# Gather slot flow control of the edge stream moved from the sync engine's relay loop into the gpsimd gather loop

A Trainium2 kernel in raw Bass, reviewed for correctness before it was run.

## The reference

~~~python
import numpy as np
import jax
import jax.numpy as jnp
def _softmax(x, axis=-1):
    return jax.nn.softmax(x, axis=axis)
def _gelu(x):
    return jax.nn.gelu(x, approximate=True)
def _silu(x):
    return jax.nn.silu(x)
def _sigmoid(x):
    return jax.nn.sigmoid(x)
def _layernorm(x, axis=-1, eps=1e-05):
    m = jnp.mean(x, axis=axis, keepdims=True)
    v = jnp.var(x, axis=axis, keepdims=True)
    return (x - m) / jnp.sqrt(v + eps)
def _scatter_add(tgt, idx, src, axis=0):
    return tgt.at[idx].add(src)
def _segment_sum(src, seg, n):
    return jax.ops.segment_sum(src, seg, n)
kernel_name = 'mk_gnn_preln_d2_gnn_r16_8c8140'
def setup_inputs(seed: int=0):
    np.random.seed(seed)
    _w = jnp.asarray
    def _rec_inputs():
        import jax
        import jax.numpy as jnp
        _gk = jax.random.key(seed)
        x = -0.0003713 + 1 * jax.random.normal(jax.random.fold_in(_gk, 1), (6250, 128), jnp.float32)
        src = jax.random.randint(jax.random.fold_in(_gk, 2), (200000,), 0, 6250, jnp.int32)
        dst = jnp.minimum((6250 * jax.random.uniform(jax.random.fold_in(_gk, 3), (200000,)) ** 2.0).astype(jnp.int32), 99999)
        _o = jnp.argsort(dst, stable=True)
        src = src[_o]
        dst = dst[_o]
        edge_attr_16 = 0.000312547 + 1.00004 * jax.random.normal(jax.random.fold_in(_gk, 12), (200000, 16), jnp.float32)
        return (x, src, dst, edge_attr_16)
    x, src, dst, edge_attr_16 = _rec_inputs()
    def _L0_gnn_setup():
        import jax, jax.numpy as jnp
        import numpy as np
        import math
        N = 6250
        E = 62500
        D = 128
        ED = 16
        L = 5
        MID = 3
        ALPHA = 0.2
        THETA = 0.2
        NEG_SLOPE_ATT = 0.2
        def _gat_layer(x, src, dst, ea, W, We, a_src, a_dst, a_edge, b, n):
            h = x @ W
            e = ea @ We
            s = (h @ a_src)[src] + (h @ a_dst)[dst] + e @ a_edge
            s = jax.nn.leaky_relu(s, NEG_SLOPE_ATT)
            smax = jax.ops.segment_max(s, dst, num_segments=n)
            ex = jnp.exp(s - jax.lax.stop_gradient(smax)[dst])
            denom = jax.ops.segment_sum(ex, dst, num_segments=n)
            alpha = ex / denom[dst]
            out = jax.ops.segment_sum(h[src] * alpha[:, None], dst, num_segments=n)
            return out + b
        def _forward(x, edge_index, edge_attr, Ws, Wes, a_srcs, a_dsts, a_edges, biases, mid_ws):
            n = x.shape[0]
            src0, dst0 = (edge_index[0], edge_index[1])
            deg = jax.ops.segment_sum(jnp.ones_like(dst0, dtype=x.dtype), dst0, num_segments=n)
            loop_attr = jax.ops.segment_sum(edge_attr, dst0, num_segments=n) / jnp.clip(deg, 1.0)[:, None]
            loops = jnp.arange(n, dtype=src0.dtype)
            src = jnp.concatenate([src0, loops])
            dst = jnp.concatenate([dst0, loops])
            ea = jnp.concatenate([edge_attr, loop_attr], axis=0)
            x0 = _gat_layer(x, src, dst, ea, Ws[0], Wes[0], a_srcs[0], a_dsts[0], a_edges[0], biases[0], n)
            h = x0
            for i in range(MID):
                c = _gat_layer(h, src, dst, ea, Ws[i + 1], Wes[i + 1], a_srcs[i + 1], a_dsts[i + 1], a_edges[i + 1], biases[i + 1], n)
                beta = math.log(THETA / (i + 1) + 1.0)
                h = (1.0 - ALPHA) * c + ALPHA * x0
                h = (1.0 - beta) * h + beta * (h @ mid_ws[i])
                h = jax.nn.leaky_relu(h, 0.01)
            return _gat_layer(h, src, dst, ea, Ws[L - 1], Wes[L - 1], a_srcs[L - 1], a_dsts[L - 1], a_edges[L - 1], biases[L - 1], n)
        key = jax.random.key(seed)
        ks = jax.random.split(key, 10)
        s = 1.0 / np.sqrt(D)
        se = 1.0 / np.sqrt(ED)
        return {'x': jax.random.normal(ks[0], (N, D), jnp.float32), 'edge_index': jax.random.randint(ks[1], (2, E), 0, N, dtype=jnp.int64), 'edge_attr': jax.random.normal(ks[2], (E, ED), jnp.float32), 'Ws': jax.random.normal(ks[3], (L, D, D), jnp.float32) * s, 'Wes': jax.random.normal(ks[4], (L, ED, D), jnp.float32) * se, 'a_srcs': jax.random.normal(ks[5], (L, D), jnp.float32) * s, 'a_dsts': jax.random.normal(ks[6], (L, D), jnp.float32) * s, 'a_edges': jax.random.normal(ks[7], (L, D), jnp.float32) * s, 'biases': jnp.zeros((L, D), jnp.float32), 'mid_ws': jax.random.normal(ks[8], (MID, D, D), jnp.float32) * s}
    _L0_gnn_all = _L0_gnn_setup()
    _L0_gnn_in = {k: v for k, v in _L0_gnn_all.items() if k in ('Ws', 'Wes', 'a_srcs', 'a_dsts', 'a_edges', 'biases', 'mid_ws')}
    del _L0_gnn_all
    def _L1_gnn_setup():
        import jax, jax.numpy as jnp
        import numpy as np
        N, E, C = (6250, 100000, 128)
        EPS = 1e-05
        def _bn(x, g, b):
            mu = jnp.mean(x, axis=0)
            var = jnp.mean((x - mu) ** 2, axis=0)
            return g * (x - mu) * jax.lax.rsqrt(var + EPS) + b
        key = jax.random.key(seed)
        ks = jax.random.split(key, 8)
        s = 1.0 / np.sqrt(C)
        return {'h': jax.random.normal(ks[0], (N, C), jnp.float32), 'src': jax.random.randint(ks[1], (E,), 0, N, jnp.int32), 'dst': jax.random.randint(ks[2], (E,), 0, N, jnp.int32), 'theta_w': jax.random.normal(ks[3], (C, C), jnp.float32) * s, 'phi_w': jax.random.normal(ks[4], (C, C), jnp.float32) * s, 'fc1_w': jax.random.normal(ks[5], (C, C), jnp.float32) * s, 'bn0_g': jnp.ones((C,), jnp.float32), 'bn0_b': jnp.zeros((C,), jnp.float32), 'bn1_g': jnp.ones((C,), jnp.float32), 'bn1_b': jnp.zeros((C,), jnp.float32)}
    _L1_gnn_all = _L1_gnn_setup()
    _L1_gnn_in = {k: v for k, v in _L1_gnn_all.items() if k in ('theta_w', 'phi_w', 'fc1_w', 'bn0_g', 'bn0_b', 'bn1_g', 'bn1_b')}
    del _L1_gnn_all
    return {'x': x, 'src': src, 'dst': dst, 'edge_attr_16': edge_attr_16, 'L0_gnn_Ws': _L0_gnn_in['Ws'], 'L0_gnn_Wes': _L0_gnn_in['Wes'], 'L0_gnn_a_srcs': _L0_gnn_in['a_srcs'], 'L0_gnn_a_dsts': _L0_gnn_in['a_dsts'], 'L0_gnn_a_edges': _L0_gnn_in['a_edges'], 'L0_gnn_biases': _L0_gnn_in['biases'], 'L0_gnn_mid_ws': _L0_gnn_in['mid_ws'], 'L1_gnn_theta_w': _L1_gnn_in['theta_w'], 'L1_gnn_phi_w': _L1_gnn_in['phi_w'], 'L1_gnn_fc1_w': _L1_gnn_in['fc1_w'], 'L1_gnn_bn0_g': _L1_gnn_in['bn0_g'], 'L1_gnn_bn0_b': _L1_gnn_in['bn0_b'], 'L1_gnn_bn1_g': _L1_gnn_in['bn1_g'], 'L1_gnn_bn1_b': _L1_gnn_in['bn1_b']}
def reference(x, src, dst, edge_attr_16, L0_gnn_Ws, L0_gnn_Wes, L0_gnn_a_srcs, L0_gnn_a_dsts, L0_gnn_a_edges, L0_gnn_biases, L0_gnn_mid_ws, L1_gnn_theta_w, L1_gnn_phi_w, L1_gnn_fc1_w, L1_gnn_bn0_g, L1_gnn_bn0_b, L1_gnn_bn1_g, L1_gnn_bn1_b):
    import jax
    import jax.numpy as jnp
    def _L0_gnn_ref(x, edge_index, edge_attr, Ws, Wes, a_srcs, a_dsts, a_edges, biases, mid_ws):
        import jax, jax.numpy as jnp
        import numpy as np
        import math
        N = 6250
        E = 62500
        D = 128
        ED = 16
        L = 5
        MID = 3
        ALPHA = 0.2
        THETA = 0.2
        NEG_SLOPE_ATT = 0.2
        def _gat_layer(x, src, dst, ea, W, We, a_src, a_dst, a_edge, b, n):
            h = x @ W
            e = ea @ We
            s = (h @ a_src)[src] + (h @ a_dst)[dst] + e @ a_edge
            s = jax.nn.leaky_relu(s, NEG_SLOPE_ATT)
            smax = jax.ops.segment_max(s, dst, num_segments=n)
            ex = jnp.exp(s - jax.lax.stop_gradient(smax)[dst])
            denom = jax.ops.segment_sum(ex, dst, num_segments=n)
            alpha = ex / denom[dst]
            out = jax.ops.segment_sum(h[src] * alpha[:, None], dst, num_segments=n)
            return out + b
        def _forward(x, edge_index, edge_attr, Ws, Wes, a_srcs, a_dsts, a_edges, biases, mid_ws):
            n = x.shape[0]
            src0, dst0 = (edge_index[0], edge_index[1])
            deg = jax.ops.segment_sum(jnp.ones_like(dst0, dtype=x.dtype), dst0, num_segments=n)
            loop_attr = jax.ops.segment_sum(edge_attr, dst0, num_segments=n) / jnp.clip(deg, 1.0)[:, None]
            loops = jnp.arange(n, dtype=src0.dtype)
            src = jnp.concatenate([src0, loops])
            dst = jnp.concatenate([dst0, loops])
            ea = jnp.concatenate([edge_attr, loop_attr], axis=0)
            x0 = _gat_layer(x, src, dst, ea, Ws[0], Wes[0], a_srcs[0], a_dsts[0], a_edges[0], biases[0], n)
            h = x0
            for i in range(MID):
                c = _gat_layer(h, src, dst, ea, Ws[i + 1], Wes[i + 1], a_srcs[i + 1], a_dsts[i + 1], a_edges[i + 1], biases[i + 1], n)
                beta = math.log(THETA / (i + 1) + 1.0)
                h = (1.0 - ALPHA) * c + ALPHA * x0
                h = (1.0 - beta) * h + beta * (h @ mid_ws[i])
                h = jax.nn.leaky_relu(h, 0.01)
            return _gat_layer(h, src, dst, ea, Ws[L - 1], Wes[L - 1], a_srcs[L - 1], a_dsts[L - 1], a_edges[L - 1], biases[L - 1], n)
        return _forward(x, edge_index, edge_attr, Ws, Wes, a_srcs, a_dsts, a_edges, biases, mid_ws)
    def _L1_gnn_ref(h, src, dst, theta_w, phi_w, fc1_w, bn0_g, bn0_b, bn1_g, bn1_b):
        import jax, jax.numpy as jnp
        import numpy as np
        N, E, C = (6250, 100000, 128)
        EPS = 1e-05
        def _bn(x, g, b):
            mu = jnp.mean(x, axis=0)
            var = jnp.mean((x - mu) ** 2, axis=0)
            return g * (x - mu) * jax.lax.rsqrt(var + EPS) + b
        n = h.shape[0]
        x_src = h[src]
        x_dst = h[dst]
        e = (x_dst - x_src) @ theta_w.T + x_src @ phi_w.T
        e = jax.nn.relu(_bn(e, bn0_g, bn0_b))
        e = e @ fc1_w.T
        e = jax.nn.relu(_bn(e, bn1_g, bn1_b))
        agg = jax.ops.segment_sum(e, dst, num_segments=n)
        cnt = jax.ops.segment_sum(jnp.ones((e.shape[0],), e.dtype), dst, num_segments=n)
        x = agg / jnp.maximum(cnt, 1.0)[:, None]
        return jax.nn.relu(x + h)
    edge_index = jnp.stack([src, dst])
    h = jnp.maximum(_layernorm(x, axis=-1), 0.0)
    x = x + _L0_gnn_ref(h, edge_index, edge_attr_16, L0_gnn_Ws, L0_gnn_Wes, L0_gnn_a_srcs, L0_gnn_a_dsts, L0_gnn_a_edges, L0_gnn_biases, L0_gnn_mid_ws)
    h = jnp.maximum(_layernorm(x, axis=-1), 0.0)
    x = x + _L1_gnn_ref(h, src, dst, L1_gnn_theta_w, L1_gnn_phi_w, L1_gnn_fc1_w, L1_gnn_bn0_g, L1_gnn_bn0_b, L1_gnn_bn1_g, L1_gnn_bn1_b)
    return x
_drawn_inputs = setup_inputs
def setup_inputs(seed=0):
    import zlib
    import numpy as np
    out = dict(_drawn_inputs(seed))
    spreads = {'L0_gnn_biases': (0.0, 0.1),
     'L1_gnn_bn0_g': (1.0, 0.2),
     'L1_gnn_bn0_b': (0.0, 0.601),
     'L1_gnn_bn1_g': (1.0, 0.2),
     'L1_gnn_bn1_b': (0.0, 0.281)}
    factors = {'edge_attr_16': 8.0,
     'L0_gnn_Wes': 8.0,
     'L0_gnn_a_srcs': 8.0,
     'L0_gnn_a_dsts': 8.0,
     'L0_gnn_a_edges': 8.0,
     'L0_gnn_mid_ws': 6.345}
    for name, (base, spread) in spreads.items():
        noise = np.random.default_rng([zlib.crc32(name.encode()), seed]).standard_normal(out[name].shape)
        drawn = base * np.exp(spread * noise) if base else spread * noise
        out[name] = jnp.asarray(drawn.astype(out[name].dtype))
    for name, factor in factors.items():
        out[name] = (out[name] * factor).astype(out[name].dtype)
    return out
~~~

## The kernel before

This version passed the check below.

Parts that the change does not touch are left out, as marked.

~~~python
import math
from contextlib import ExitStack
import numpy as np
import concourse.bass as bass
from concourse import mybir
ALU = mybir.AluOpType
ACT = mybir.ActivationFunctionType
AX = mybir.AxisListType
F32 = mybir.dt.float32
BF16 = mybir.dt.bfloat16
I32 = mybir.dt.int32
U32 = mybir.dt.uint32
P = 128
G = 4
GE = G * P
RING = 16
TURN = 2 * RING
UN = 8
AHEAD = 16
BATCH_GROUPS = 4
NO_NODE = 1 << 14
BIG = 2.0 ** 100
NO_MAX = 1e20
ATT_SLOPE, OUT_SLOPE = 0.2, 0.01
ALPHA, THETA = 0.2, 0.2
EPS = 1e-5
# ... lines 27 to 33 left out
def at(i):
    return slice(i, i + 1) if isinstance(i, int) else bass.ds(i, 1)
def span(start, size):
    return slice(start, start + size) if isinstance(start, int) else bass.ds(start, size)
def past(i, n):
    return i >= n if isinstance(i, int) else True
def software_pipeline(eng, n, unroll, stages, begin=None):
    low, high = min(o for o, _ in stages), max(o for o, _ in stages)
    first = -(-(unroll - low) // unroll)
# ... lines 43 to 91 left out
def gnn_kernel(nc, x, src, dst, edge_attr_16, Ws, Wes, a_srcs, a_dsts, a_edges, biases, mid_ws,
               theta_w, phi_w, fc1_w, bn0_g, bn0_b, bn1_g, bn1_b, out):
    N, C = x.shape
    E = src.shape[0]
    ED = edge_attr_16.shape[1]
    L = Ws.shape[0]
    assert C == P and L == 5
    NB = -(-N // P)
    TAIL = N - (NB - 1) * P
    BATCH = 8
    NQ = -(-E // GE)
    LAST = E - (NQ - 1) * GE
    NG = -(-(NQ + NB - 1) // UN) * UN
    NGP = 4
    NR = NGP * P
    PREP = NG - NB + 1
    ROWS = 456
    NBATCH = NG // BATCH_GROUPS
    TILES = BATCH_GROUPS * G
    LOOK, VALUES, TURNED, ADDED = BATCH_GROUPS + 3, BATCH_GROUPS + 1, BATCH_GROUPS + 2, 2
    NTURN = -(-NQ // RING)
    USES = [len(range(k, NQ, RING)) for k in range(RING)]
    HALVES = [len(range(h, NTURN, 2)) for h in range(2)]
    QT = -(-NQ // NGP)
    EP = max(p for p in range(1, P + 1) if E % p == 0)
    ET = E // EP
    CH = 32
    CQ = 8
    NCH = NQ // CQ
    TC = P // ED
    HW = L + 1
# ... lines 123 to 125 left out
    TW = P + 3
    TABLE_PARTS = max(p for p in range(1, 9) if NB % p == 0)
    PB = NB // TABLE_PARTS
    LANE_BITS = 7
    QUAD_BITS = 9
    assert 1 << QUAD_BITS == GE and RING & (RING - 1) == 0
    betas = [math.log(THETA / (i + 1) + 1.0) for i in range(mid_ws.shape[0])]
    src_dram = nc.dram_tensor("sources_by_quad", [NTURN * RING * GE], I32, kind="Internal").ap()
    lane_dram = nc.dram_tensor("ends_by_lane", [E, 2], F32, kind="Internal").ap()
    lane_attr_dram = nc.dram_tensor("attributes_by_lane", [E, ED], F32, kind="Internal").ap()
    sorted_dram = nc.dram_tensor("ends_by_node", [E, 2], F32, kind="Internal").ap()
    sorted_attr_dram = nc.dram_tensor("attributes_by_node", [E, ED], F32, kind="Internal").ap()
    row_dram = nc.dram_tensor("group_table", [NR, 6], I32, kind="Internal").ap()
    done_dram = nc.dram_tensor("groups_done", [NR], I32, kind="Internal").ap()
    base_dram = nc.dram_tensor("group_bases", [NR], F32, kind="Internal").ap()
    fresh_dram = nc.dram_tensor("group_opens_quad", [NR], F32, kind="Internal").ap()
    order_dram = nc.dram_tensor("blocks_by_last_group", [NR], I32, kind="Internal").ap()
    tables = [nc.dram_tensor(f"node_table{i}", [NB * P, TW], F32, kind="Internal").ap() for i in range(2)]
    e0_dram = nc.dram_tensor("edge_features", [P, NQ * GE], F32, kind="Internal").ap()
# ... lines 145 to 147 left out
    with ctx:
        def sb(name, shape, dt=F32):
            return ctx.enter_context(nc.sbuf_tensor(name, shape, dt))
        def sem(name):
            return ctx.enter_context(nc.semaphore(name))
# ... lines 153 to 199 left out
        bank = [ctx.enter_context(nc.psum_tensor(f"bank{i}", [P, 512], F32)) for i in range(8)]
# ... lines 201 to 254 left out
        FLAGS_AT = NGP * GE
        PREV_AT = 2 * ET + 14 * P
# ... lines 257 to 384 left out
        rows_kept = sem("rows_kept")
        waited = {e: sem(f"waited_{e}") for e in ("dve", "pool", "sp", "act", "pe")}
        bn_act = sem("bn_act")
        bn_pe = sem("bn_pe")
# ... lines 389 to 404 left out
        out_stored = sem("out_stored")
        def stand_alone(eng, name):
            eng.sem_inc(waited[name], 1)
        IN_RANGE = "the tables' entries are counts of quads and blocks, clamped where they are made"
        def group_words(eng, r, low, high, waited_against=None):
# ... lines 410 to 412 left out
            return [nc.s_assert_within(w, min_val=0, max_val=n - 1,
                                       skip_runtime_bounds_check_because=None if i == waited_against else IN_RANGE)
                    for i, (w, n) in enumerate(zip(words, (NB, NQ, RING, NB, NB, RING)[low:high]))]
        def order_word(eng, j):
# ... lines 417 to 444 left out
        with nc.Block() as block:
# ... lines 446 to 455 left out
            @block.gpsimd
            def _(pool):
                c = Chain(pool, pool_chain)
                c.link(nc.gpsimd.memset(x0[:, NB - 1, :], 0.0))
# ... lines 460 to 559 left out
        LANDED = 16 * 3
# ... lines 561 to 581 left out
        CHUNKS, KEY_LOADS = ET // CH, 5
        SCATTERS = 32 * CH
        PASS_LINKS = 7 + 3 * P
# ... lines 585 to 609 left out
        def make_slots(dve, n):
# ... lines 611 to 618 left out
            with dve.Fori(0, P) as b:
                Chain(dve, slot_count, b + n * P).link(
                    nc.vector.tensor_scalar(out=hit_f, in0=keys_f, scalar1=lane_row[0:EP, at(b)], scalar2=None,
                                            op0=ALU.is_equal, op1=ALU.add, accum_out=bin_count[0:EP, at(b)]))
                stand_alone(dve, "dve")
            dve.wait_ge(slot_counted, n + 1)
            c.link(nc.vector.tensor_copy(bin_total, bank[6][:, P:2 * P]))
# ... lines 626 to 629 left out
            with dve.Fori(0, P) as b:
# ... lines 631 to 633 left out
                c.link(nc.vector.tensor_tensor_scan(run_f, hit_i, hit_i, bin_starts[0:EP, at(b)], ALU.add, ALU.bypass))
                stand_alone(dve, "dve")
                c.link(nc.vector.copy_predicated(slot_f, hit_i, run_f))
                stand_alone(dve, "dve")
            def place(i, k, turn):
                if past(i, 2):
                    dve.wait_ge(scattered[k], SCATTERS * (turn + n * (CHUNKS // 2)))
                    stand_alone(dve, "dve")
                nc.vector.tensor_copy(slot_ring[:, k, :], slot_f[:, span(i * CH, CH)]).then_inc(chunk_made, 1)
            software_pipeline(dve, CHUNKS, 2, [(0, place)])
        def count_slots(pe, n):
            pe.wait_ge(slot_count, (n + 1) * P)
            nc.tensor.matmul(bank[6][:, 0:P], before[0:EP, :], bin_count[0:EP, :], start=True, stop=True)
            nc.tensor.matmul(bank[6][:, P:2 * P], ones[0:EP, :], bin_count[0:EP, :], start=True, stop=True)\
                .then_inc(slot_counted, 1)
        def scatter_all(pool, n):
            _, _, _, ends_to, attributes_to = by_pass[n]
            def scatter(i, k, turn):
                pool.wait_ge(chunk_made, i + (n * CHUNKS + 1))
                pool.wait_ge(chunk_landed[k], LANDED * (turn + (n * (CHUNKS // 2) + 1)))
                stand_alone(pool, "pool")
                for t in range(CH):
                    nc.gpsimd.indirect_dma_start(
                        ends_to, bass.IndirectOffsetOnAxis(ap=slot_ring[:, k, t:t + 1], axis=0),
                        chunk[:, k, t, :], None).then_inc(scattered[k], 16)
                    nc.gpsimd.indirect_dma_start(
                        attributes_to, bass.IndirectOffsetOnAxis(ap=slot_ring[:, k, t:t + 1], axis=0),
                        chunk_attr[:, k, t, :], None).then_inc(scattered[k], 16)
            software_pipeline(pool, CHUNKS, 2, [(0, scatter)])
            for k in range(2):
                pool.wait_ge(scattered[k], SCATTERS * (CHUNKS // 2) * (n + 1))
            pool.sem_inc(all_scattered, 1)
        with nc.Block() as block:
            @block.sync
            def _(sp):
                unordered = sp.value_load(flag[0:1, 0:1], min_val=0, max_val=1)
                with sp.If(unordered == 0):
                    load_quad_dst(sp, dst, False)
# ... lines 672 to 679 left out
            def _(dve):
                unordered = dve.value_load(flag[0:1, 0:1], min_val=0, max_val=1)
                with dve.If(unordered == 1):
                    for n in range(2):
                        make_slots(dve, n)
            @block.tensor
            def _(pe):
                unordered = pe.value_load(flag[0:1, 0:1], min_val=0, max_val=1)
                with pe.If(unordered == 1):
                    for n in range(2):
                        count_slots(pe, n)
            @block.gpsimd
            def _(pool):
                unordered = pool.value_load(flag[0:1, 0:1], min_val=0, max_val=1)
                with pool.If(unordered == 1):
                    for n in range(2):
                        scatter_all(pool, n)
        hp, hp_t, part, own = (node_ring[:, i, :, :] for i in range(4))
        def prepare_rows(block, call, sources, turned, weights, evacuate, table):
# ... lines 699 to 701 left out
            def _(sp):
                to, of = table
                for part_no in range(TABLE_PARTS):
                    blocks = slice(part_no * PB, (part_no + 1) * PB)
                    sp.wait_ge(rows_copied, n0 + (part_no + 1) * PB)
                    stand_alone(sp, "sp")
                    sp.dma_start(to[:, blocks, :], of[:, blocks, :]).then_inc(table_stored, 16)
                sp.wait_ge(table_stored, 16 * TABLE_PARTS * (call + 1))
                stand_alone(sp, "sp")
            @block.vector
            def _(dve):
                software_pipeline(dve, NB, 2, sources(dve))
            @block.tensor
            def _(pe):
# ... lines 716 to 720 left out
                def project(i, k, turn):
# ... lines 722 to 724 left out
                    nc.tensor.matmul(bank[4 + k][:, 0:width], hp_t[:, k, :], weights, start=True, stop=True)\
                        .then_inc(rows_made, 1)
                software_pipeline(pe, NB, 2, [(0, turn_rows), (-1, project)])
            @block.scalar
            def _(act):
# ... lines 730 to 734 left out
                def copy_rows(i, k, turn):
                    act.wait_ge(rows_made, n0 + i + 1)
                    evacuate(i, bank[4 + k][:, 0:width]).then_inc(rows_copied, 1)
                software_pipeline(act, NB, 2, [(0, copy_turned), (-1, copy_rows)])
        LN_LINKS = 8
        def normalise(block, call, rows_in):
# ... lines 741 to 749 left out
                c.link(nc.vector.tensor_add(ln_mv[:, :, 0], mean_e, mean_o))
                c.link(nc.vector.tensor_sub(half_gap, mean_e, mean_o))
                c.link(nc.vector.tensor_scalar(out=ln_mv[:, :, 0], in0=ln_mv[:, :, 0], scalar1=0.5, scalar2=None,
                                               op0=ALU.mult))
                c.link(nc.vector.tensor_mul(half_gap, half_gap, half_gap))
                c.link(nc.vector.tensor_add(sq_e, sq_e, sq_o))
                c.link(nc.vector.scalar_tensor_tensor(out=sq_e, in0=half_gap, scalar=C / 4.0, in1=sq_e,
                                                      op0=ALU.mult, op1=ALU.add))
                dve.wait_ge(ln_act, call + 1)
                c.link(nc.vector.reciprocal(ln_mv[:, :, 1], ln_stat[:, :, 3]))
                c.link(nc.vector.tensor_mul(ln_mv[:, :, 1], ln_mv[:, :, 1], real_rows[:, :]))
            @block.scalar
            def _(act):
                act.wait_ge(ln_chain, call * LN_LINKS + 6)
                nc.scalar.activation(ln_stat[:, :, 3], ln_stat[:, :, 2], ACT.Sqrt, bias=eps_col[:, :], scale=1.0 / C)\
                    .then_inc(ln_act, 1)
        def block_of(t, b):
            return t[:, at(b), :].rearrange("p a c -> p (a c)")
        def rows_of(t, b):
            return t[:, at(b), 1:P + 1].rearrange("p a c -> p (a c)")
        def norm_rows(call):
            def sources(dve):
                def make(i, k, turn):
                    if past(i, 2):
                        dve.wait_ge(src_transposed, call * NB + i - 1)
                    nc.vector.tensor_scalar(out=hp[:, k, :], in0=block_of(x0, i), scalar1=ln_mv[:, at(i), 0],
                                            scalar2=ln_mv[:, at(i), 1], op0=ALU.subtract, op1=ALU.mult)\
                        .then_inc(src_made, 1)
                return [(0, make)]
            return sources
        def relu_turned(to, of):
            return nc.scalar.activation(to, of, ACT.Relu)
        def biased_turned(to, of):
            return nc.scalar.activation(to, of, ACT.Identity, bias=bias_cols[:, 0:1])
        def to_hx(i, product):
            return nc.scalar.activation(hx[:, at(i), 1:TW].rearrange("p a c -> p (a c)"), product, ACT.Copy)
        def to_acc(i, product):
            return nc.scalar.activation(acc[:, at(i), 1:TW].rearrange("p a c -> p (a c)"), product, ACT.Copy)
        hx_table = (tab_blocks[0], hx)
        acc_table = (tab_blocks[1][:, :, 1:TW], acc[:, :, 1:TW])
        def load_first_turns(sp):
            for half in range(2):
                sp.dma_start(idx[:, half, :, :], idx_turns[half], allow_slow_non_contiguous=True).then_inc(idx_landed[half], 16)
        def open_stream(sp):
            load_first_turns(sp)
            sp.sem_inc(slots_open, RING)
        def stream_rows(block, layer):
            q0 = layer * NQ
            @block.sync
            def _(sp):
                def load_idx(i, k, turn):
                    if k % RING == 0 and past(i, TURN):
                        half = k // RING
                        sp.dma_start(idx[:, half, :, :], idx_turns[at(turn * 2 + half)].rearrange("t p s q -> (t p) s q"),
                                     allow_slow_non_contiguous=True)\
                            .then_inc(idx_landed[half], 16)
                def relay(i, k, turn):
                    s = k % RING
                    sp.wait_ge(rows_landed[s], 16 * G * (layer * USES[s] + turn * 2 + (k // RING + 1)))
                    sp.sem_inc(quads_ready, 1)
                def open_slot(i, k, turn):
                    if past(i, RING):
                        groups = sp.value_load(done_of[0:1, at(i - RING)], min_val=1, max_val=NG)
                        sp.wait_ge(slot_free, groups + layer * NG)
                        sp.sem_inc(slots_open, 1)
                software_pipeline(sp, NQ, TURN, [(12, load_idx), (0, relay), (6, open_slot)])
                if 1 <= layer < L:
                    load_first_turns(sp)
                    sp.wait_ge(slot_free, (layer + 1) * NG)
                    sp.sem_inc(slots_open, RING)
                if layer == L - 1:
                    sp.dma_start(fresh_of, fresh_dram.rearrange("(a g) -> a g", a=1)[:, 0:NG].broadcast_to([P, NG]))\
                        .then_inc(fresh_landed, 16)
                    for part_no in range(TABLE_PARTS):
                        blocks_of = slice(part_no * PB, (part_no + 1) * PB)
                        sp.wait_ge(v_scaled, part_no + 1)
                        sp.dma_start(tab_blocks[L % 2][:, blocks_of, 1:P + 1], acc[:, blocks_of, 1:P + 1])\
                            .then_inc(table_stored, 16)
            @block.gpsimd
            def _(pool):
                if layer == L:
                    pool.wait_ge(table_stored, 16 * TABLE_PARTS * 3)
                elif layer > 1:
                    pool.wait_ge(rows_stored, 16 * NB * (layer - 1))
                def gather(i, k, turn):
                    half, s = k // RING, k % RING
                    if s == 0:
                        pool.wait_ge(idx_landed[half], 16 * (layer * HALVES[half] + turn + 1))
                    pool.wait_ge(slots_open, q0 + i + 1)
                    stand_alone(pool, "pool")
                    for q in range(G):
                        nc.gpsimd.indirect_dma_start(
                            rows[:, s, q * TW:(q + 1) * TW], None, tables[layer % 2],
                            bass.IndirectOffsetOnAxis(ap=idx[:, half, s, q:q + 1].bitcast(U32), axis=0))\
                            .then_inc(rows_landed[s], 16)
                software_pipeline(pool, NQ, TURN, [(0, gather)])
        def words_of(slot, word):
            return rows[:, at(slot), :].rearrange("p a (q w) -> p (a q) w", w=TW)[:, :, word]
        def quad_dst(quad):
            return dst_of[:, at(quad), :].rearrange("p a (q b) -> p (a q) b", b=1).broadcast_to([P, G, P])
        def base_of(i):
            return group_base[:, at(i)]
        lanes_by_tile = lane_row[:, :].rearrange("p (a c) -> p a c", a=1).broadcast_to([P, G, P])
        START_LINKS = 9
        TILE_LINKS, CARRY_LINKS, SHIFT_LINKS = 4, 8, 11
        SCAN_LINKS = TILE_LINKS + CARRY_LINKS + SHIFT_LINKS
        WEIGHTS_AT = TILE_LINKS + CARRY_LINKS + 6
        NORM_LINKS = 3
        def attend(block, layer):
            g0 = layer * NG
            q0 = layer * NQ
            b0 = layer * NBATCH
            first, last = layer == 0, layer == L - 1
            state = hx if first else acc
            room = first_scratch if first else scratch
            n0, m0 = (layer + 1) * NB, (layer - 1) * NB
            start0 = layer * START_LINKS
            PIECES = 8 if first else 3
            stream_rows(block, layer)
            def again(i, n):
                return not first or past(i, n)
            def groups(*stages):
                return [(offset, stage, 0, NG) for offset, stage in stages]
            def blocks(*stages):
                return [(offset, stage, PREP, PREP + NB) for offset, stage in stages]
            def place_of(k):
                return (k // BATCH_GROUPS) % 2, (k % BATCH_GROUPS) * G
            turned_bank = [bank[r][:, 0:GE // 2].bitcast(BF16) for r in range(2)]
            turned_logit, turned_keep = bank[2][0:TILES, P:2 * P], bank[2][0:TILES, 2 * P:3 * P]
            spread_ends = bank[2][0:TILES, 3 * P:3 * P + 4 * TILES]
            turned_top = bank[2][:, 0:TILES]
            values = [bank[r][:, 0:TILES * 6] for r in (3, 7)]
            tail, head, inner, begins = (room.ends[:, i, :] for i in range(4))
            carry, back = room.carried[:, 0, :], room.carried[:, 1, :]
            @block.vector
            def _(dve):
                c = Chain(dve, start_chain, start0)
                logit, pair, rest = small[:, 2, :], small[:, 3:5, :], small[:, 5:7, :]
                if first:
# ... lines 889 to 892 left out
                    c.link(nc.vector.memset(acc[:, :, :], 0.0))
                else:
                    dve.wait_ge(rows_copied, n0)
                    c.link(nc.vector.tensor_add(logit, acc[:, :, P + 1], acc[:, :, P + 2]))
# ... lines 897 to 901 left out
                if not first:
# ... lines 903 to 905 left out
                    nc.vector.memset(acc[:, :, 0], 1.0)
                else:
                    dve.sem_inc(start_chain, 2)
                    c.n += 2
                pieces = room.block_values.rearrange("p b (a w) -> p w a b", w=3)
# ... lines 911 to 913 left out
                c.link(nc.vector.tensor_sub(pieces[:, 2], rest, pieces[:, 1]))
                stand_alone(dve, "dve")
                now = {}
                def step_words(s):
                    return group_words(dve, s + LOOK, 1, 4, waited_against=0)
                def fetch(s):
                    if isinstance(s, int) and s + LOOK >= ROWS:
                        return
                    now["quad"], now["slot"], now["late_block"] = now.pop("next", None) or step_words(s)
                    if last and isinstance(s, int) and s == PREP:
                        dve.wait_ge(x_landed, 64)
                        bias_blocks = bias_last[:, :].rearrange("p (a c) -> p a c", a=1).broadcast_to([P, NB, P])
                        nc.vector.tensor_add(x0[:, :, :], x0[:, :, :], bias_blocks).then_inc(last_bias, 1)
                        dve.wait_ge(last_bias, 1)
                def make_mask(i, k, b):
                    if again(i, AHEAD):
                        dve.wait_ge(slot_free, g0 + i - (AHEAD - 1))
                    nc.vector.scalar_tensor_tensor(out=mask[:, k, :].rearrange("p (q c) -> p q c", c=P),
                                                   in0=lanes_by_tile, scalar=base_of(i), in1=quad_dst(now["quad"]),
# ... lines 933 to 935 left out
                def add_terms(i, k, b):
                    quad, slot = now["quad"], now["slot"]
                    r, t = place_of(k)
                    dve.wait_ge(quads_ready, quad + (q0 + 1))
                    of_edges = terms[:, at(quad), :, layer:HW:L - layer].rearrange("p a q w -> p (a q) w")
                    nc.vector.tensor_add(room.edge[:, r, t:t + G, :],
                                         rows[:, at(slot), :].rearrange("p a (q w) -> p (a q) w", w=TW)[:, :, P + 1:P + 3],
                                         of_edges).then_inc(edges_made, 1)
                def top_by_tile(i, k, b):
# ... lines 945 to 948 left out
                    c.link(nc.vector.tensor_copy(room.keep[:, 0:P], turned_keep))
                    nc.vector.tensor_reduce(room.inner, room.keep[:, 1:P], AX.X, ALU.min)
                    c.link(nc.vector.tensor_tensor_scan(room.ahead, room.keep[:, 0:P], turned_logit, -BIG,
                                                        ALU.min, ALU.max))
                    c.link(nc.vector.tensor_tensor_scan(room.back, room.keep[:, P:0:-1], room.ahead[:, ::-1], -BIG,
                                                        ALU.min, ALU.max))
                    c.link(nc.vector.tensor_copy(carry[:, 0:1], carry[:, TILES:TILES + 1]))
                def top_by_batch(i, k, b):
# ... lines 957 to 960 left out
                    c.link(nc.vector.tensor_copy(room.ends.rearrange("p a t -> p (a t)"), spread_ends))
                    nc.vector.tensor_tensor(out=room.through, in0=inner, in1=begins, op=ALU.min)
                    c.link(nc.vector.tensor_tensor(out=room.through_back[:, 0:TILES - 1], in0=inner[:, 0:TILES - 1],
                                                   in1=begins[:, 1:TILES], op=ALU.min))
                    nc.vector.tensor_tensor_scan(carry[:, 1:TILES + 1], room.through, tail, carry[:, 0:1],
                                                 ALU.min, ALU.max)
                    c.link(nc.vector.tensor_tensor_scan(room.back_row, room.through_back[:, ::-1], head[:, ::-1], -BIG,
                                                        ALU.min, ALU.max))
                    c.link(nc.vector.tensor_tensor(out=back[:, 0:TILES - 1], in0=room.back_row[:, TILES - 2::-1],
                                                   in1=begins[:, 1:TILES], op=ALU.min))
                    own_tile = ident[0:TILES, 0:TILES].rearrange("p (a t) -> p a t", a=1).broadcast_to([TILES, 2, TILES])
                    c.link(nc.vector.tensor_mul(room.own, room.carried[:, :, 0:TILES], own_tile))
                    c.link(nc.vector.reduce_sum(room.into, room.own, AX.X))
                    c.link(nc.vector.tensor_tensor_scan(room.ahead, room.keep[:, 0:P], turned_logit, room.into[:, 0:1],
                                                        ALU.min, ALU.max))
                    c.link(nc.vector.tensor_tensor_scan(room.tile_top[:, ::-1], room.keep[:, P:0:-1],
                                                        room.ahead[:, ::-1], room.into[:, 1:2], ALU.min, ALU.max))
                def shift_edges(i, k, b):
                    if k % BATCH_GROUPS:
# ... lines 980 to 984 left out
                    edge_logit, top_logit = room.logit[:, 0, :], room.logit[:, 1, :]
                    n = 2 if first else 1
                    dve.wait_ge(values_spread, g0 + i + BATCH_GROUPS)
                    dve.wait_ge(tops_turned, b0 + b + 1)
# ... lines 989 to 992 left out
                    c.link(nc.vector.scalar_tensor_tensor(out=room.begun, in0=carry[0:1, 0:1], scalar=edge[0:1, 0, 1:2],
                                                          in1=dst_value[0:1, 0:1], op0=ALU.min, op1=ALU.add))
                    nc.vector.memset(edge[0:1, 0, 1:2], -BIG)
                    nc.vector.scalar_tensor_tensor(out=room.logit, in0=room.logit, scalar=ATT_SLOPE, in1=room.logit,
# ... lines 997 to 1008 left out
                    c.link(nc.vector.scalar_tensor_tensor(out=room.change[:, 0, :], in0=edge[:, :, 1], scalar=0.0,
                                                          in1=room.fall, op0=ALU.min, op1=ALU.max))
                    pieces = room.parts[:, r, :, :].rearrange("p t w -> p w t")
                    piece = [pieces[:, w:w + 3 * n - 2:3] for w in range(3)]
# ... lines 1013 to 1017 left out
                def add_change(i, k, b):
                    changed = bank[4 + (k + 1) % 2][:, 3 * P:]
                    if again(i, 1):
                        dve.wait_ge(slot_free, g0 + i)
                    dve.wait_ge(change_summed, g0 + i + 1)
                    if first:
# ... lines 1024 to 1029 left out
                def accumulate(i, k, b):
                    late = now["late_block"]
                    dve.wait_ge(rescale_made, g0 + i + 1)
                    dve.wait_ge(slot_free, g0 + i + 1)
                    dve.wait_ge(change_summed, g0 + (min(i + 2, NG) if isinstance(i, int) else i + 2))
                    if again(i, 1):
                        dve.wait_ge(acc_added, (2 if first else 1) * i if first else NG * (layer + 1) + i)
                    of_block = acc[:, at(late), 0:P + 1].rearrange("p a c -> p (a c)")
                    if first:
# ... lines 1039 to 1051 left out
                def invert_weight(i, k, b):
                    now["whole_block"] = order_word(dve, i - PREP)
                    dve.wait_ge(acc_added, NG * (layer + 1) + i)
                    stand_alone(dve, "dve")
                    nc.vector.reciprocal(share[:, k % 2, :], acc[:, at(now["whole_block"]), 0]).then_inc(share_made, 1)
# ... lines 1057 to 1123 left out
            def _(pe):
# ... lines 1125 to 1176 left out
                def sum_change(i, k, b):
# ... lines 1178 to 1182 left out
                    elif not first:
                        pe.wait_ge(acc_added, NG * (layer + 1) + i - 2)
                    if again(i, 2):
                        pe.wait_ge(change_added, g0 + i - 1)
# ... lines 1187 to 1190 left out
                def weigh(i, k, b):
# ... lines 1192 to 1198 left out
                    elif not first:
                        pe.wait_ge(acc_added, NG * (layer + 1) + i - 1)
                    if again(i, 1):
                        pe.wait_ge(change_added, g0 + i)
# ... lines 1203 to 1207 left out
                    for q in range(G):
                        ins = nc.tensor.matmul(bank[4 + r][:, 0:P + 1], room.weighted[:, r, q * P:(q + 1) * P],
                                               rows[:, at(slot), q * TW:q * TW + P + 1].rearrange("p a w -> p (a w)"),
                                               start=(q == 0), stop=(q == G - 1))
                    ins.then_inc(slot_free, 1)
                turned_at, mixed_at, product_at = bank[6][:, 0:P], bank[6][:, P:2 * P], bank[6][:, 2 * P:4 * P]
                def turn_rows(i, k, b):
# ... lines 1215 to 1227 left out
                def project(i, k, b):
                    j = i - PREP
                    pe.wait_ge(src_copied, n0 + (min(j + 2, NB) if isinstance(i, int) else j + 2))
                    pe.wait_ge(rows_copied, n0 + j)
                    if last:
# ... lines 1233 to 1249 left out
            def _(act):
# ... lines 1251 to 1256 left out
                def weigh_mask(i, k, b):
# ... lines 1258 to 1260 left out
                    if again(i, 2):
                        act.wait_ge(slot_free, g0 + i - 1)
                    for q in range(G):
                        ins = nc.scalar.activation(room.weighted[:, k % 2, q * P:(q + 1) * P], mask[:, k, q * P:(q + 1) * P],
# ... lines 1265 to 1276 left out
                def hot_lanes(i, k, b):
                    if past(i, 2):
                        act.wait_ge(slot_free, g0 + i - 1)
                    nc.scalar.activation(hot[:, k % 2, :], mask[:, k, :], ACT.Copy).then_inc(lanes_hot, 1)
                def copy_turned(i, k, b):
# ... lines 1282 to 1367 left out
        FIRST_LOADS, COUNT_AT, CHUNK_LOADS = 8, 32, 40
        START_BANKS = (4, 5, 7, 0)
        N_CHUNKS = NCH + 1
# ... lines 1371 to 1376 left out
        with nc.Block() as block:
# ... lines 1378 to 1386 left out
            def _(sp):
# ... lines 1388 to 1397 left out
                sp.dma_start(group_rows[:, :, :], row_dram[0:ROWS, :].rearrange("(a g) w -> a g w", a=1))\
                    .then_inc(tables_loaded, 16)
                sp.dma_start(done_of[:, :], done_dram[0:NQ].rearrange("(a g) -> a g", a=1)).then_inc(tables_loaded, 16)
                sp.dma_start(group_base[:, :], base_dram.rearrange("(a g) -> a g", a=1)[:, 0:NG].broadcast_to([P, NG]))\
                    .then_inc(tables_loaded, 16)
                load_attributes_of(sp, range(CHUNK_LOADS, N_CHUNKS))
                sp.wait_ge(tables_loaded, 48)
                sp.wait_ge(summed, 2)
                sp.dma_start(order_dram.rearrange("(p j) -> p j", j=NGP), order_i[:, :]).then_inc(order_loaded, 16)
# ... lines 1407 to 1409 left out
            @block.gpsimd
            def _(pool):
                pool.wait_ge(table_stored, 16 * TABLE_PARTS)
            @block.tensor
            def _(pe):
# ... lines 1415 to 1431 left out
                def turn_attributes(i, k, turn):
                    r = k % 2
                    pe.wait_ge(attr_landed[k], 16 * (turn + 1) + (32 if i == NCH else 0) if isinstance(i, int)
                               else 16 * (turn + 1))
                    if past(i, 2):
# ... lines 1437 to 1489 left out
            def _(dve):
# ... lines 1491 to 1570 left out
                nc.vector.tensor_copy(order_i[:, :], shared).then_inc(summed, 1)
                dve.wait_ge(tables_loaded, 48)
                dve.wait_ge(dst_copied, 2 * NGP)
                dve.wait_ge(terms_copied, N_CHUNKS)
            attend(block, 0)
        MERGE_LINKS = 9
# ... lines 1577 to 1603 left out
        def scale_sums(block, layer):
            @block.gpsimd
            def _(pool):
                def scale(i, k, turn):
                    if past(i, 2):
                        pool.wait_ge(own_made, layer * NB + i - 1)
                        stand_alone(pool, "pool")
                    nc.gpsimd.tensor_mul(part[:, k, :], rows_of(acc, i), from_acc[:, at(i)].broadcast_to([P, P]))\
# ... lines 1612 to 1652 left out
        with nc.Block() as block:
# ... lines 1654 to 1657 left out
            def _(act):
# ... lines 1659 to 1666 left out
                def place_rows(i, k, turn):
                    act.wait_ge(quads_ready, now["quad"] + (q0 + 1))
                    if past(i, 4):
                        act.wait_ge(feat_summed, i - 3)
# ... lines 1671 to 1673 left out
                    nc.scalar.activation(rows_st[:, k % 4, :].rearrange("p (q c) -> p q c", q=G),
                                         rows[:, at(now["slot"]), :].rearrange("p a (q w) -> p (a q) w", w=TW)[:, :, 1:P + 1],
                                         ACT.Identity, scale=fresh_of[:, at(i)]).then_inc(slot_free, 1)
                def place_u(i, k, turn):
                    if past(i, 2):
# ... lines 1679 to 1682 left out
                def store(i, k, turn):
# ... lines 1684 to 1687 left out
                    stand_alone(act, "act")
                    act.dma_start(e0_dram[:, span(quad * GE, GE)], feat[:, k % 4, :]).then_inc(feat_stored, 16)
                software_pipeline(act, NG, UN, [(2, place_rows), (0, place_u), (-2, store)], fetch)
                act.wait_ge(feat_stored, 16 * NG)
            @block.tensor
            def _(pe):
                def spread_lanes(i, k, turn):
                    r = k % 2
                    pe.wait_ge(slot_free, g0 + i + 1)
                    if past(i, 2):
                        pe.wait_ge(hot_made, i - 1)
# ... lines 1699 to 1754 left out
        FILL = NQ * GE / E
# ... lines 1756 to 1786 left out
        with nc.Block() as block:
            @block.sync
            def _(sp):
                def load(i, k, turn):
                    if past(i, 8):
                        sp.wait_ge(relu_made, i - 7)
                    sp.dma_start(feat_in[:, k, :], e0_dram[:, span(i * GE, GE)]).then_inc(feat_landed[k], 16)
                software_pipeline(sp, NQ, BATCH, [(0, load)])
            @block.scalar
# ... lines 1796 to 1823 left out
        EMPTY = (NQ * GE - E) / E
# ... lines 1825 to 1864 left out
        with nc.Block() as block:
            @block.gpsimd
            def _(pool):
                software_pipeline(pool, NG, BATCH, [(0, hots(nc.gpsimd, pool, "pool", range(2, G), c_hot_late))])
            @block.sync
            def _(sp):
                def load(i, k, turn):
                    quad = group_word(sp, i, 1, NQ)
                    if past(i, 8):
                        sp.wait_ge(c_relu, i - 7)
                    sp.dma_start(feat_in[:, k, :], e0_dram[:, span(quad * GE, GE)]).then_inc(feat_landed[k], 16)
                software_pipeline(sp, NG, BATCH, [(0, load)])
            @block.scalar
# ... lines 1878 to 1971 left out
_INS = ['x', 'src', 'dst', 'edge_attr_16', 'L0_gnn_Ws', 'L0_gnn_Wes', 'L0_gnn_a_srcs', 'L0_gnn_a_dsts',
        'L0_gnn_a_edges', 'L0_gnn_biases', 'L0_gnn_mid_ws', 'L1_gnn_theta_w', 'L1_gnn_phi_w', 'L1_gnn_fc1_w',
        'L1_gnn_bn0_g', 'L1_gnn_bn0_b', 'L1_gnn_bn1_g', 'L1_gnn_bn1_b']
def kernel(**inputs):
# ... lines 1976 to 1979 left out
    for name in _INS:
        a = np.ascontiguousarray(inputs[name])
        arrays[f"in_{name}"] = a
        args.append(nc.dram_tensor(f"in_{name}", a.shape, mybir.dt.from_np(a.dtype), kind="ExternalInput").ap())
    shape = tuple(inputs['x'].shape)
    out = nc.dram_tensor("out", shape, F32, kind="ExternalOutput").ap()
# ... lines 1986 to 1989 left out
~~~

## The change

The ring of 16 row slots used to be reopened by the sync engine, which read `done_of`, waited on `slot_free` and passed the news to gpsimd through `slots_open`. The change lets gpsimd make that check itself: it loads four `done_of` entries at a time and waits on `slot_free` directly before it refills a slot. `slots_open` shrinks to one increment per layer, which still says that the first ring of slots is ready. This takes a semaphore hop and a register load per quad off the sync engine, so that it only loads indices and relays landed rows.

~~~diff
--- before.py
+++ after.py
@@ -791,9 +791,9 @@
             for half in range(2):
                 sp.dma_start(idx[:, half, :, :], idx_turns[half], allow_slow_non_contiguous=True).then_inc(idx_landed[half], 16)
         def open_stream(sp):
             load_first_turns(sp)
-            sp.sem_inc(slots_open, RING)
+            sp.sem_inc(slots_open, 1)
         def stream_rows(block, layer):
             q0 = layer * NQ
             @block.sync
             def _(sp):
@@ -806,18 +806,13 @@
                 def relay(i, k, turn):
                     s = k % RING
                     sp.wait_ge(rows_landed[s], 16 * G * (layer * USES[s] + turn * 2 + (k // RING + 1)))
                     sp.sem_inc(quads_ready, 1)
-                def open_slot(i, k, turn):
-                    if past(i, RING):
-                        groups = sp.value_load(done_of[0:1, at(i - RING)], min_val=1, max_val=NG)
-                        sp.wait_ge(slot_free, groups + layer * NG)
-                        sp.sem_inc(slots_open, 1)
-                software_pipeline(sp, NQ, TURN, [(12, load_idx), (0, relay), (6, open_slot)])
+                software_pipeline(sp, NQ, TURN, [(12, load_idx), (0, relay)])
                 if 1 <= layer < L:
                     load_first_turns(sp)
                     sp.wait_ge(slot_free, (layer + 1) * NG)
-                    sp.sem_inc(slots_open, RING)
+                    sp.sem_inc(slots_open, 1)
                 if layer == L - 1:
                     sp.dma_start(fresh_of, fresh_dram.rearrange("(a g) -> a g", a=1)[:, 0:NG].broadcast_to([P, NG]))\
                         .then_inc(fresh_landed, 16)
                     for part_no in range(TABLE_PARTS):
@@ -830,14 +825,25 @@
                 if layer == L:
                     pool.wait_ge(table_stored, 16 * TABLE_PARTS * 3)
                 elif layer > 1:
                     pool.wait_ge(rows_stored, 16 * NB * (layer - 1))
+                now = {}
                 def gather(i, k, turn):
                     half, s = k // RING, k % RING
                     if s == 0:
                         pool.wait_ge(idx_landed[half], 16 * (layer * HALVES[half] + turn + 1))
-                    pool.wait_ge(slots_open, q0 + i + 1)
-                    stand_alone(pool, "pool")
+                    if isinstance(i, int) and i == 0:
+                        pool.wait_ge(slots_open, layer + 1)
+                        stand_alone(pool, "pool")
+                    if layer == 0 and isinstance(i, int) and i == RING:
+                        pool.wait_ge(tables_loaded, 48)
+                    if past(i, RING):
+                        if k % G == 0:
+                            _, now["done"] = nc.values_load_multi_w_load_instructions(
+                                done_of[0:1, span(i - RING, min(G, NQ - i) if isinstance(i, int) else G)],
+                                engines=(pool.engine,), min_val=1, max_val=NG)
+                        pool.wait_ge(slot_free, now["done"][k % G] + layer * NG)
+                        stand_alone(pool, "pool")
                     for q in range(G):
                         nc.gpsimd.indirect_dma_start(
                             rows[:, s, q * TW:(q + 1) * TW], None, tables[layer % 2],
                             bass.IndirectOffsetOnAxis(ap=idx[:, half, s, q:q + 1].bitcast(U32), axis=0))\
~~~

## The check

The check is the build for the chip, then a run in the instruction-level simulator with its race detector on. The run must end, and the outputs must be finite and agree with the reference within bounds. The ways it can end:

A. it passes
B. a data race: two accesses to the same memory (SBUF, PSUM or DRAM) that nothing orders, a PSUM bank conflict among them
C. a semaphore race: a wait that different increments can meet, or an increment or clear that is not ordered with a wait and can change what the wait sees
D. deadlock or hang: instructions wait on each other for ever, whether the build finds the cycle, the simulator stops, or the run times out
E. NaN or inf turns up in an output or on the way
F. wrong values: finite, but they differ from the reference by more than the check allows
G. a read of memory that was never written or still holds another tile's data, or an access out of bounds
H. the build refuses the kernel: no space, an operand or instruction that the hardware rules do not allow, or a check of the builder such as low-precision accumulation
I. the chip stops the program with an error

## The review, before the run

Sizes: E = 200000 and GE = 512, so NQ = 391. NB = 49, NG = 440, RING = 16, TURN = 32, and layers run 0 to 5.

**`slots_open` counts.** Gpsimd now waits `slots_open >= layer + 1`, once, at `i == 0`.
- In the old code layer l needed l·391 + 16 to finish its first ring. Each layer gave 375 from `open_slot`, and every other opening gave 16, so exactly l + 1 openings preceded layer l.
- Those openings are `open_stream` and the tail `if 1 <= layer < L`. That tail serves layers 2 to 5, so `open_stream` must serve layers 0 and 1; its calls are not shown.
- Each opening is now worth 1, so the count is l + 1 when layer l starts.
- The next increment comes after `sp.wait_ge(slot_free, (layer + 1) * NG)`. That is after every gather of the layer, so it cannot meet the wait early.

**Refilling `rows[:, s]`.** Gather i overwrites the slot of quad i − 16.
- Gpsimd waits `slot_free >= done[i-16] + layer*NG`, the same condition the sync engine used.
- `slot_free` rises once per group, in order: by PE's `weigh` in layers 0 to 4, and by ACT's `place_rows` in layer 5.
- DVE's read in `add_terms` precedes `weigh`, as it did before. The sync hop added no protection for readers.

**`rows_landed[s]`.** The increments of the next use must follow the relay's wait for this use. The path is relay wait, `quads_ready`, `add_terms` (or `place_rows`), `weigh`, `slot_free`, gpsimd, new DMA. It holds without `slots_open`.

**`idx` reuse.** `load_idx(i)` runs at sync step i − 12, after `relay(i-13)`. The half it overwrites served quads i − 32 to i − 17, all landed by then. This never relied on `open_slot`. `load_first_turns` at the end of a layer follows all 391 relays.

**`done_of` on gpsimd.** This is a new reader of a DMA-written buffer.
- In layer 0, gpsimd waits `tables_loaded >= 48` at `i == RING`. Three loads of 16 make 48, so none can be missing.
- The pipeline has offset 0 and unroll 32, so `first` = 1. Steps 0 to 31 are Python integers, and the test `isinstance(i, int) and i == RING` does fire.
- Later layers inherit this by program order.
- The old sync loop also read `done_of` only after that count, so the wait adds no dependency.

**Batches of four.** Loads happen at `k % G == 0`.
- The prologue first needs a value at i = 16, where k = 16.
- The loop starts at k = 0 and so does the tail at i = 384.
- The tail loads `min(4, 7)` = 4 entries from 368, then `min(4, 3)` = 3 from 372. The last index is 374, below 391.
- `now["done"][k % G]` is therefore never stale or out of range. The table is static, so reading it early is harmless.

**Deadlock.** Gpsimd blocks in order on the same groups as before. The groups counted by `done[i-16]` look about seven groups ahead, well inside 16 slots. The relay no longer blocks on `slot_free`, which removes a dependency. `load_idx(i)` needs only relays up to i − 13, already issued when gpsimd reaches gather i.

**Sync pipeline shape.** Removing the offset-6 stage leaves low = 0 and high = 12, so the peeled steps are unchanged.

**DRAM tables.** The `table_stored` and `rows_stored` waits are kept before the first gather. Layer 1 keeps its order through sync's `table_stored` wait in `prepare_rows` and the end of that block.

**Builder.** Gpsimd already uses `value_load` and waits on run-time values such as `i + (n * CHUNKS + 1)`. The operand is a [1, 4] row on one partition, and four live registers are modest. Values are checked to 1..NG, as before. Numerics are untouched.

**Least trusted place.** The `values_load_multi_w_load_instructions` call with a dynamic four-wide slice on gpsimd, together with the unseen callers of `open_stream`. Neither gives a concrete failure.

Chances: A 88%, B 3%, C 2%, D 3%, E 0.5%, F 1%, G 1%, H 1%, I 0.5%.

Forecast: A

## The result

The version passed the check. It also gave the right result on a Trainium2 chip.

## An earlier try

An earlier version of this change read memory that it had not written, or went out of bounds:

~~~text
RuntimeError: Attempt to read data for sbuf tensor done_of (id: 36) accessed memory that's uninitialized
~~~

From that version to this one:

~~~diff
--- before.py
+++ after.py
@@ -828,18 +828,20 @@
                     pool.wait_ge(rows_stored, 16 * NB * (layer - 1))
                 now = {}
                 def gather(i, k, turn):
                     half, s = k // RING, k % RING
                     if s == 0:
                         pool.wait_ge(idx_landed[half], 16 * (layer * HALVES[half] + turn + 1))
                     if isinstance(i, int) and i == 0:
                         pool.wait_ge(slots_open, layer + 1)
                         stand_alone(pool, "pool")
+                    if layer == 0 and isinstance(i, int) and i == RING:
+                        pool.wait_ge(tables_loaded, 48)
                     if past(i, RING):
                         if k % G == 0:
                             _, now["done"] = nc.values_load_multi_w_load_instructions(
                                 done_of[0:1, span(i - RING, min(G, NQ - i) if isinstance(i, int) else G)],
                                 engines=(pool.engine,), min_val=1, max_val=NG)
                         pool.wait_ge(slot_free, now["done"][k % G] + layer * NG)
                         stand_alone(pool, "pool")
                     for q in range(G):
                         nc.gpsimd.indirect_dma_start(
~~~

## Which parts matter

Each of these was run through the same check:

- the change without its part at lines 795 to 795 (from `sp.sem_inc(slots_open, RING)`) of the kernel before: passed the check
- the change without its part at lines 810 to 815 (from `def open_slot(i, k, turn):`) of the kernel before: passed the check
- the change without its part at lines 838 to 839 (from `pool.wait_ge(slots_open, q0 + i + 1)`) of the kernel before: deadlocked ("DeadlockException: Deadlock detected! / simulate(): machine quiescent with 5 timeline(s) still parked — deadlock: /   core 0 I-13687: parked on SemWait { wait: SyncWait { sync_type: semaphore, id: 181, ant_name: Some("mask_turned"), wait_mode: sem_ge_imm, wait_value: Some(3), wait_reg: None }, receive_overhead_ns: 4 }")

## Why

The change moves two things from sync to gpsimd: the read of `done_of` and the wait on `slot_free`. The pass rests mostly on what orders that read, and the earlier try decides this point.

**First read of `done_of`.** Sync fills `done_of` with one of three loads that count on `tables_loaded`, and the shown code has sync wait `sp.wait_ge(tables_loaded, 48)` in the block that ends with `attend(block, 0)`. The old reader, `open_slot`, was sync itself, so that wait covered it by program order.

Gpsimd shares none of that order. In that block its shown wait ahead of the stream is `table_stored`. Gathers 0 to 15 skip the `past(i, RING)` branch and need no slot back, so gpsimd can reach gather 16 early. There the register load stands before the `slot_free` wait, so `slot_free` cannot order it either.

The earlier try lacked only `pool.wait_ge(tables_loaded, 48)` and stopped with "sbuf tensor done_of (id: 36) accessed memory that's uninitialized". It did have `pool.wait_ge(slots_open, layer + 1)`, so the first opening does not imply that the tables are in. The guard is a build-time test on an integer `i`. That the added lines removed the error shows that it fires.

The count must be the full 48. The Trainium skill's page "DMA: Bandwidth & Descriptors" says that only the full increment means the data has landed; a lower total could be made up from parts of the three loads.

**Slot reuse.** Gather i overwrites the slot of quad i − 16 after `pool.wait_ge(slot_free, now["done"][k % G] + layer * NG)`. This is the condition sync used, on the same semaphore. A missing `layer * NG` would let this wait pass at once in the layers after the first, because no shown code lowers `slot_free` (not run).

**Batches of four.** The register load sits at `k % G == 0`. The first needed one is at i = 16. The tail from 384 loads entries 368 to 371 and then 372 to 374. The `min(G, NQ - i)` is not what keeps the last load in range: a fourth entry would be 375, below NQ = 391.

**The old wait against the new counts.** With lines 838 to 839 left as they were, gpsimd waits for `q0 + i + 1`. In layer 0, gather 0 needs 1, which `open_stream` gives. Gather 1 needs 2. The next increment in the shown code is at the end of a later layer's sync program, and sync cannot finish layer 0's relays, because `relay(1)` waits for rows that gather 1 never requested. That run deadlocked; the wait it prints, on `mask_turned`, is not the `slots_open` wait.

**How much `slots_open` carries.** Two variants make the wait `layer + 1` early to meet. Keeping `sp.sem_inc(slots_open, RING)` in `open_stream` puts 16 there at the first opening, while the largest wait is 6. Keeping `open_slot` in the sync pipeline adds 375 per layer. Both passed.

- In layer 0, and in layer 1 if `open_stream` opens it, `idx_landed` is a second order, since `load_first_turns` comes just before the increment.
- In layer 5, the last seven stores counted by `table_stored` follow sync's wait for `(layer + 1) * NG`.
- In layers 2 to 4, `rows_stored` is the likely cover, but its increments are in lines left out.

So the evidence does not settle whether the later layers need this gate. It does show that removing `open_slot` is not needed for correctness in the simulator.

## On a chip

This version also gave the right result on a Trainium2 chip. The two variants in which `slots_open` no longer holds back the later layers were run in the check only, so no run shows whether other waits suffice there under a chip's timing. What a chip would have done with the earlier try's unwritten `done_of` is not run either.

## The review in hindsight

The forecast was right. The step that decided it was treating `done_of` as having "a new reader of a DMA-written buffer", finding `tables_loaded >= 48`, counting the three loads, and checking that the integer test on `i` fires in the peeled steps. The earlier try confirms that this was the dangerous place.

One small weakness lies in the `slots_open` part. "The next increment comes after `sp.wait_ge(slot_free, (layer + 1) * NG)`" describes the tail, not the `open_stream` call that the review itself assigns to layer 1. The review listed those unseen callers among the least trusted places, which is fair. It named the `table_stored` and `rows_stored` waits for the DRAM tables, but did not ask whether they, or `load_first_turns` with `idx_landed`, also hold back a layer's first gathers from the slots. Two variants in which the `slots_open` count is met early still passed, so the pass in the check did not depend on that count, though nothing shown makes the count itself wrong.

## What to carry to other kernels

When a table read moves from one engine to another, look for the waits that the old engine had made earlier in its own program; the new engine does not get them from its own program order, so check whether some semaphore carries them over. Check also that the new wait stands before the read: here the `slot_free` wait came after the register load and could not protect it. Where several DMAs in flight together share a semaphore, check that the wait counts the increments of all of them and that no later DMA whose issuer has not waited for them can add to the count before the wait is met. When a semaphore's increments are rescaled, change the waits with them: the old per-quad wait against one increment per layer deadlocked.
